# A change to a kernel

A Trainium2 kernel in raw Bass. Each change is traced through the code before it is run; then its result is given, and at the end why.

## The inputs

From the reference program:

~~~python
kernel_name = 'mk_prb_d2_jaxref_r8_6572c2'
~~~

The reference program's inputs, by name, type and shape:

~~~text
L0_attn_u: float32 [2, 1024, 256]
L0_attn_a: float32 [256]
L0_attn_b: float32 [256]
L0_attn_c: float32 [256]
L0_attn_d: float32 [256]
L0_attn_gate_w: float32 [256, 256]
L0_attn_gate_b: float32 [256]
L0_attn_d_lr_u: float32 [256, 4]
L0_attn_d_lr_v: float32 [4, 256]
L0_ffn_W_syn: float32 [1024, 256]
L0_ffn_b_syn: float32 [1024]
L0_ffn_W_out: float32 [256, 1024]
L0_ffn_b_out: float32 [256]
L0_ffn_gamma: float32 [256]
L0_ffn_beta: float32 [256]
L1_attn_Wq: float32 [2048, 256]
L1_attn_Wk: float32 [2048, 256]
L1_attn_Wv: float32 [2048, 256]
L1_attn_Wg: float32 [2048, 256]
L1_attn_Wo: float32 [256, 2048]
L1_attn_Ws1: float32 [16, 256]
L1_attn_Ws2: float32 [1024, 16]
L1_attn_bs2: float32 [1024]
L1_attn_g_norm_weight: float32 [128]
L1_ffn_lut: float32 [16]
L1_ffn_gate_idx: int32 [688, 256]
L1_ffn_up_idx: int32 [688, 256]
L1_ffn_down_idx: int32 [256, 688]
~~~

## The kernel

This version passes the check below. Parts that the changes do not touch are left out, as marked.

~~~python
from contextlib import ExitStack
import numpy as np
import concourse.bass as bass
from concourse import mybir
F32 = mybir.dt.float32
BF16 = mybir.dt.bfloat16
F16 = mybir.dt.float16
I32 = mybir.dt.int32
ALU = mybir.AluOpType
ACT = mybir.ActivationFunctionType
AX = mybir.AxisListType
P = 128
# ... lines 13 to 17 left out
HEADS, DK, M = 16, 128, 64
GH = 4
GROUPS = HEADS // GH
HD = HEADS * DK
NSYN = 1024
KN = NSYN // P
TOPK = max(1, int(NSYN * (1.0 - 0.9)))
ROUNDS = (TOPK + 7) // 8
INTER = 688
KI = (INTER + P - 1) // P
LAST = INTER - (KI - 1) * P
LUT = 16
LN_EPS = 1e-5
CLAMP = 32.0
QK_SCALE = float(DK) ** -0.5
LOW = -3.0e38
LUT_AT = (0, KD * INTER, 2 * KD * INTER)
LUT_END = LUT_AT[2] + KI * D
# ... lines 36 to 47 stand in the diff
X_SCALE = 512.0
W_TOP = 2.0 ** 14
BLOCKS = 8
W_FIRST = ((2, 6), (1, 5), (0, 4), (3, 7))
VZ = GZ = 7
def reached(eng, sem, tile, per_tile, nth):
    value = tile * per_tile + nth
    if isinstance(value, int) and value <= 0:
        return
    eng.wait_ge(sem, value)
def unit(eng, sem, tile, group, nth=1, per_unit=1):
    reached(eng, sem, tile, GROUPS * per_unit, group * per_unit + nth)
def slot(head):
    return 2 * (1 - head % 2) + head // 2
def o_slot(head):
    return 2 * (head % 2) + head // 2
def build(nc, a, out):
    with ExitStack() as ctx:
        def sb(name, shape, dt=F32):
            return ctx.enter_context(nc.sbuf_tensor(name, shape, dt))
        def sem(name):
            return ctx.enter_context(nc.semaphore(name))
        bank = ctx.enter_context(nc.psum_tensor("bank", [P, 8, 512], F32))
# ... lines 71 to 74 left out
        ws2 = sb("ws2", [17, HEADS * M])
# ... lines 76 to 86 left out
        ident = sb("ident", [P, P])
# ... lines 88 to 94 left out
        s_qk = sb("s_qk", [P, HEADS * M])
        s_v = sb("s_v", [P, HEADS // 2, DK])
        csum = sb("csum", [P, HEADS * M])
# ... lines 98 to 128 left out
        qkT = cut(1024)
        v_sb = cut(1024).rearrange("p (b n) -> p b n", b=2)
        es = cut(512).rearrange("p (b n) -> p b n", b=2)
        esT = cut(512).rearrange("p (b n) -> p b n", b=2)
        enz = cut(256)
        am = cut(512)
        wm = cut(512)
        ox = cut(256)
        pr = cut(256)
        pT = cut(256)
        osq = cut(512)
        o_sb = cut(512)
        ogT = cut(512)
        sg = cut(1024).rearrange("p (b n) -> p b n", b=2)
        small = sb("small", [P, 6, GH])
# ... lines 144 to 177 left out
        diag = [x.bitcast(BF16).rearrange("p (k n) -> p k n", k=LUT)
                for x in (s_qk[:, :], s_v[:, :, :].rearrange("p h n -> p (h n)"), csum[:, :])]
# ... lines 180 to 185 left out
        ld_misc = sem("ld_misc")
        ld_gate = sem("ld_gate")
        ld_syn = sem("ld_syn")
        ld_w = [sem(f"ld_w{n}") for n in range(BLOCKS)]
        ld_o = sem("ld_o")
        ld_lut = sem("ld_lut")
        st_xy = sem("st_xy")
        v_stat = sem("v_stat")
        g_rstd = sem("g_rstd")
        v_xn = sem("v_xn")
        t_xn = sem("t_xn")
        c_xn = sem("c_xn")
        t_gate = sem("t_gate")
        c_gate = sem("c_gate")
        v_ug = sem("v_ug")
# ... lines 201 to 206 stand in the diff
        z_hi = sem("z_hi")
        c_rope = sem("c_rope")
        g_lo = sem("g_lo")
        v_lo = sem("v_lo")
        c_hi = sem("c_hi")
        v_scale = sem("v_scale")
        t_max = sem("t_max")
        c_sq = sem("c_sq")
        g_diag = sem("g_diag")
        c_wo = sem("c_wo")
        ld_ident = sem("ld_ident")
        v_idx = sem("v_idx")
        v_deff = sem("v_deff")
        t_y = sem("t_y")
# ... lines 221 to 238 left out
        z_sb = sem("z_sb")
# ... lines 240 to 264 left out
        v_sg = sem("v_sg")
        p_qkT = sem("p_qkT")
        c_qkT = sem("c_qkT")
        p_cs = sem("p_cs")
        c_cs = sem("c_cs")
        v_enz = sem("v_enz")
        p_esT = sem("p_esT")
        c_esT = sem("c_esT")
        p_a = sem("p_a")
        v_a = sem("v_a")
        p_ok = sem("p_ok")
        p_su = sem("p_su")
        v_su = sem("v_su")
        v_soft = sem("v_soft")
        c_soft = sem("c_soft")
        p_pT = sem("p_pT")
        c_pT = sem("c_pT")
        p_w2 = sem("p_w2")
# ... lines 283 to 291 stand in the diff
        p_s2 = sem("p_s2")
        v_s2 = sem("v_s2")
        p_wo = sem("p_wo")
        v_fin = sem("v_fin")
        p_gate = sem("p_gate")
        p_up = sem("p_up")
        c_fth = sem("c_fth")
        v_f = sem("v_f")
        st_out = sem("st_out")
        block = ctx.enter_context(nc.Block())
        def apart(eng):
            eng.sem_inc(spare, 1)
        def tiles(eng, step):
            for g in range(GROUPS):
# ... lines 306 to 322 left out
        def _(sp):
# ... lines 324 to 326 left out
            sp.dma_start(ident[:], a["ident"]).then_inc(ld_ident, 16)
# ... lines 328 to 381 left out
            def step(i, g):
                now, nxt, prv, prv2, tile1, tile2 = parts(i, g)
                if g == 0 and tile2:
# ... lines 385 to 390 left out
                if g == 2 and tile2:
# ... lines 392 to 400 left out
        def _(pe):
            def mm(o, lhsT, rhs, start, stop):
                return pe.matmul(o, lhsT, rhs, start=start, stop=stop)
            def l0_xnT(j):
                reached(pe, z_xn, j, 1, 1)
                for k in range(KD):
                    ins = pe.transpose(bank[:, 5, k * P:(k + 1) * P], xn[:, k * P:(k + 1) * P], ident[:])
                ins.then_inc(z_t, 1)
            def l0_z(j):
                reached(pe, z_part, j, 5, 5)
                for c in range(2):
# ... lines 412 to 414 left out
                    for s in range(3):
                        for k in range(KD):
                            ins = mm(bank[:, Z_BANKS[c], :], x_part[:, s, k * P:(k + 1) * P], t_syn[:, k, c * 512:(c + 1) * 512], n == 0, n == 5)
                            n += 1
                    ins.then_inc(z_mm, 1)
            def l0_hT(j):
                reached(pe, z_hid, j, 1, 1)
                for n in range(KN):
                    ins = pe.transpose(bank[:, 5 + n // 4, (n % 4) * P:(n % 4 + 1) * P], zw[:, n * P:(n + 1) * P], ident[:])
                ins.then_inc(z_hT, 1)
            def l0_out(j):
                reached(pe, z_hc, j, 1, 1)
                for n in range(KN):
                    ins = mm(bank[:, 3, 0:D], hT[:, n, :], t_out[:, n, :], n == 0, n == KN - 1)
                ins.then_inc(z_out, 1)
            def l0_xT(j):
                reached(pe, z_v, j, VZ, VZ)
                for k in range(KD):
                    ins = pe.transpose(bank[:, 3, k * P:(k + 1) * P], norm[:, k * P:(k + 1) * P], ident[:])
                ins.then_inc(z_x2t, 1)
            pe.wait_ge(ld_ident, 32)
            for n in range(8):
                k, q = n // 4, n % 4
                for t in range(4):
                    pe.wait_ge(v_xn, 4 * q + t + 1)
                    ins = pe.transpose(bank[:, n, t * P:(t + 1) * P], xn_all[:, 4 * q + t, k * P:(k + 1) * P], ident[:])
# ... lines 441 to 444 left out
            mm(bank[:, 7, 0:2], ones_m, scales[:, 0:2], True, True).then_inc(t_tern, 1)
            pe.wait_ge(ld_gate, 64)
            for n in range(8):
# ... lines 448 to 450 left out
                for k in range(KD):
                    ins = mm(bank[:, n, :], gate_wT[:, k, e * P:(e + 1) * P], xnT_all[:, k, c * 512:(c + 1) * 512], k == 0, k == KD - 1)
                ins.then_inc(t_gate, 1)
            def table(*steps):
                for m in steps:
# ... lines 456 to 464 left out
                    for s in range(3):
                        for c in range(3):
                            lo, hi = c * 512, min(w, (c + 1) * 512)
                            ins = mm(bank[:, first + c, 0:hi - lo], diag[s][:, k, :], hot[:, k % 2, lo:hi],
                                     k == 0 and s == 0, k == LUT - 1 and s == 2)
                    ins.then_inc(t_hot, 1)
            def y_back(*pairs):
                for n in pairs:
                    if n > 1:
                        pe.wait_ge(v_xy, n - 1)
                    for t in range(2):
                        tile = 2 * n + t
                        for k in range(KD):
                            pe.wait_ge(v_scan, Y_STEPS * (2 * (tile // SEQ_TILES) + k + 1))
                            ins = pe.transpose(bank[:, 6 + n % 2, t * D + k * P:t * D + (k + 1) * P], ys[:, k, tile * P:(tile + 1) * P], ident[:])
# ... lines 480 to 483 left out
            for k in range(KD):
                ins = mm(bank[0:4, 3, 0:NB], lr_u[:, k, :], u_sum[:, k, :], k == 0, k == KD - 1)
            ins.then_inc(t_lr, 1)
            pe.wait_ge(c_lr, 1)
            for k in range(KD):
                ins = mm(bank[:, 4, k * NB:(k + 1) * NB], lr_v[:, k * P:(k + 1) * P], r42, True, True)
# ... lines 490 to 494 left out
            reached(pe, z_sb, 0, 2, 2)
# ... lines 496 to 505 left out
            mm(bank[:, 4, 0:BLOCKS], ones_m, w_sq, True, True).then_inc(t_max, 1)
# ... lines 507 to 520 left out
            def project(o, m, g):
                n = 0
                for xs, ws in ((0, 0), (0, 1), (1, 0)):
                    for k in range(KD):
                        b = KD * m + k
                        ins = mm(o, x_f16[:, xs, k * P:(k + 1) * P], w_f16[:, b // 4 * 4 + (b + 1) % 4, ws, g * 512:(g + 1) * 512], n == 0, n == 5)
                        n += 1
                return ins
            def step(i, g):
                now, nxt, prv, prv2, tile1, tile2 = parts(i, g)
                n1, p1, p2 = (g + 1) % GROUPS, (g - 1) % GROUPS, (g - 2) % GROUPS
                if now:
                    unit(pe, g_rope, i, g, 2, 2)
                    for h in range(2 * GH):
                        ins = pe.transpose(bank[:, h // GH, (h % GH) * P:(h % GH + 1) * P], qk[:, h * P:(h + 1) * P], ident[:])
                    ins.then_inc(p_qkT, 1)
                    unit(pe, c_es, i, g)
                    if g == 0:
                        reached(pe, reset_qk, i, 2, 2)
                    if g == 2 and tile1:
                        reached(pe, z_v, i + 1, VZ, 1)
                    mm(bank[:, 3, 0:256], tri[:], es[:, g % 2, :], True, False)
                    mm(bank[:, 3, 0:256], last_row[:], csum[:, g * 256:(g + 1) * 256], False, True).then_inc(p_cs, 1)
                if prv:
                    unit(pe, v_soft, i, g - 1, N_SOFT, N_SOFT)
                    unit(pe, v_s2, i, g - 2)
                    if g == 1 and tile2:
                        reached(pe, z_c, i + 2, 1, 1)
# ... lines 549 to 565 stand in the diff
                    reached(pe, v_f, i, V_F, 0)
                    for c in range(KI):
                        r = P if c < KI - 1 else LAST
                        ins = mm(bank[:, 2, 0:D], f_th[0:r, c, :], w_down[0:r, c, :], False, False)
                    ins.then_inc(p_down, 1)
                if g == 0 and now:
                    ffn(w_gate, 0, p_gate)
                if g == 3 and now:
                    ffn(w_up, 0, p_up)
                if now:
                    unit(pe, v_sg, i, g)
# ... lines 577 to 584 stand in the diff
                    if p2 == 0:
                        reached(pe, v_fin, i, 1, 0)
                    for h in range(GH):
# ... lines 588 to 600 stand in the diff
                    for k in range(KD):
                        ins = mm(bank[0:16, 3, 0:P], ws1[:, k, :], xT[:, k, :], k == 0, k == KD - 1)
                    ins.then_inc(p_s1, 1)
                if nxt:
                    if g == 0:
                        reached(pe, v_f, i, V_F, V_F // 2)
                    if g == 3:
                        reached(pe, v_f, i, V_F, V_F)
                    project(bank[:, 0, :], 0, n1)
                    project(bank[:, 1, :], 1, n1).then_inc(p_qk, 1)
                if now:
                    unit(pe, v_a, i, g)
                    unit(pe, v_su, i, g - GROUPS)
                    for h in range(GH):
                        s = (GH * g + h) * M
# ... lines 616 to 621 stand in the diff
                    ins.then_inc(p_su, 1)
                if prv:
                    unit(pe, v_w2, i, g - 1)
                    unit(pe, v_s2, i, g - 1 - GROUPS)
                    if g == 1:
                        reached(pe, reset_v, i, 1, 1)
                    if now:
                        unit(pe, c_v, i, g)
                    else:
                        unit(pe, c_v, i, g - 1)
                    for h in range(GH):
                        lo, q, w = (h % 2) * M, h // 2, slot(h) * P
                        o = bank[:, 6 + h % 2, q * P:(q + 1) * P]
                        mm(o, wm[:, w:w + P], v_sb[:, p1 % 2, h * P:(h + 1) * P], True, False)
                        ins = mm(o, pT[lo:lo + M, q * P:(q + 1) * P], s_v[lo:lo + M, 2 * p1 + q, :], False, True)
                    ins.then_inc(p_o, 1)
                if nxt:
                    if g == 3:
                        reached(pe, c_s1, i + 1, 1, 1)
# ... lines 641 to 647 stand in the diff
                        unit(pe, v_su, i, g)
                    for h in range(GH):
                        lo, q = (h % 2) * M, h // 2
                        ins = mm(bank[lo:lo + M, 5, q * P:(q + 1) * P], es[:, p1 % 2, h * M:(h + 1) * M], v_sb[:, p1 % 2, h * P:(h + 1) * P], True, True)
                    ins.then_inc(p_s2, 1)
                if nxt:
                    if now:
# ... lines 655 to 661 stand in the diff
                if g == 0 and tile2:
                    if prv:
                        unit(pe, v_s2, i, g - 1)
                    else:
                        unit(pe, v_su, i, g)
# ... lines 667 to 673 stand in the diff
                        unit(pe, c_v, i, g + 1)
                        l0_z(i + 2)
                    if tile1:
                        unit(pe, v_sc, i, g + 1)
                        l0_out(i + 1)
            def ffn(w, first, done):
                for c in range(KI):
                    r = P if c < KI - 1 else LAST
                    for k in range(KD):
                        ins = mm(bank[0:r, first + c // 3, (c % 3) * P:(c % 3 + 1) * P], w[:, k, c * P:c * P + r], xT[:, k, :], k == 0, k == KD - 1)
                ins.then_inc(done, 1)
            step(0, -1)
            tiles(pe, step)
        @block.scalar
        def _(act):
            def copy(o, i_, scale=1.0):
                return act.activation(o, i_, ACT.Copy, scale=scale)
            for n in range(8):
                act.wait_ge(t_xn, n + 1)
                copy(xnT_all[:, n // 4, (n % 4) * 512:(n % 4 + 1) * 512], bank[:, n, :]).then_inc(c_xn, 1)
            act.wait_ge(ld_gate, 64)
            act.activation(aa, cols[:, 0, :], ACT.Tanh).then_inc(c_aa, 1)
            for n in range(8):
                e = n // 4
                act.wait_ge(t_gate, n + 1)
                act.activation(ug[:, e, (n % 4) * 512:(n % 4 + 1) * 512], bank[:, n, :], ACT.Sigmoid,
                               bias=cols[:, 4, e:e + 1]).then_inc(c_gate, 1)
            act.wait_ge(t_lr, 1)
            copy(r42, bank[0:4, 3, 0:NB]).then_inc(c_lr, 1)
            def l0_xnT(j):
                reached(act, z_t, j, 1, 1)
                reached(act, z_part, j, 5, 0)
                copy(xnT[:], bank[:, 5, 0:D]).then_inc(z_c, 1)
            def l0_hT(j):
                reached(act, z_hT, j, 1, 1)
                copy(hT, bank[:, 5:7, :]).then_inc(z_hc, 1)
            def l0_xT(j):
                reached(act, z_x2t, j, 1, 1)
                reached(act, p_up, j, 1, 0)
                copy(xT[:], bank[:, 3, 0:D]).then_inc(z_x2, 1)
                unit(act, p_g, j, 0, 0)
                unit(act, p_v, j, 0, 0)
                copy(x_f16[:, 0, :], bank[:, 3, 0:D], X_SCALE).then_inc(z_hi, 1)
            def table(n):
                at, w = LUT_PARTS[n]
                act.wait_ge(t_hot, LUT * (n + 1))
                for c in range(3):
                    lo, hi = c * 512, min(w, (c + 1) * 512)
                    copy(w_lut[:, at + lo:at + hi], bank[:, (0 if n % 2 == 0 else 3) + c, 0:hi - lo], 0.5 if n == 2 else 1.0).then_inc(c_lut, 1)
            def squares(done, *blocks):
                for n, b in enumerate(blocks, done):
# ... lines 725 to 728 left out
                    act.activation(arena[:, 1024:3072], src, ACT.Square, accum_out=w_sq[:, b:b + 1]).then_inc(c_sq, 1)
# ... lines 730 to 736 left out
            def w_high(n):
                for b in W_FIRST[n]:
# ... lines 739 to 741 left out
                    if b < 4:
                        act.activation(w_f16[:, (b + 1) % 4, 0, :], src, ACT.Copy, scale=w_scale).then_inc(c_hi, 1)
                    else:
                        act.activation(src, src, ACT.Copy, scale=w_scale).then_inc(c_scaled, 1)
                        act.wait_ge(c_scaled, n + 1)
                        copy(w_f16[:, 4 + (b + 1) % 4, 0, :], src).then_inc(c_hi, 1)
            act.wait_ge(v_scale, 8)
            w_high(0)
            w_high(1)
            act.activation(rope_tab[:], rope_tab[:], ACT.Copy, scale=unscale).then_inc(c_rope, 1)
            l0_hT(0)
            w_high(2)
            act.wait_ge(ld_o, 16)
            wo_flat = wo[:, :, :].rearrange("p h n -> p (h n)")
            act.activation(wo_flat, wo_flat, ACT.Copy, scale=half_norm).then_inc(c_wo, 1)
            w_high(3)
            table(2)
            l0_xT(0)
            def step(i, g):
                now, nxt, prv, prv2, tile1, tile2 = parts(i, g)
                p1 = (g - 1) % GROUPS
                if now:
# ... lines 764 to 784 stand in the diff
                    for r, b, lo, w, k0 in F_PARTS:
                        act.activation(f_th[0:r, k0:k0 + w // P, :].rearrange("p k t -> p (k t)"), bank[0:r, b, lo:lo + w],
                                       ACT.Tanh, scale=0.5).then_inc(c_fth, 1)
                if g == 3 and tile1:
                    l0_xT(i + 1)
                if (g == 3 and tile1) or g == -1:
                    reached(act, p_s1, i + 1 if g == 3 else i, 1, 1)
# ... lines 792 to 805 stand in the diff
                    unit(act, p_v, i, g + 1)
                    unit(act, p_s2, i, g - 1)
                    act.activation(v_sb[:, (g + 1) % 2, :], bank[:, 7, :], ACT.Copy, scale=unscale).then_inc(c_v, 1)
                if g == 1 and tile1:
# ... lines 810 to 816 stand in the diff
            step(0, -1)
            tiles(act, step)
        @block.vector
        def _(dve):
            tt, ts, stt = dve.tensor_tensor, dve.tensor_scalar, dve.scalar_tensor_tensor
            def l0_xn(j):
                reached(dve, l_x, j, 16, 16)
                reached(dve, z_t, j, 1, 0)
                reached(dve, z_xnb, j, 1, 0)
                ts(xn[:], x_in[:], mean1[:, bass.ds(j, 1), 0:1].rearrange("p a b -> p (a b)"), rstd1[:, bass.ds(j, 1)], ALU.subtract, ALU.mult).then_inc(z_xn, 1)
            def l0_zsb(j):
                reached(dve, z_hid, j, 1, 0)
                for c in range(2):
                    reached(dve, z_mm, j, 2, c + 1)
                    stt(z[:, c * 512:(c + 1) * 512], bank[:, Z_BANKS[c], :], scales[:, 2:3], b_syn[:, c * 512:(c + 1) * 512], ALU.mult, ALU.add).then_inc(z_sb, 1)
            def l0_top(j, steps):
                for n in steps:
                    r, strike = n // 2, n % 2
                    if n == 0:
                        reached(dve, z_sb, j, 2, 2)
                    else:
                        reached(dve, z_top, j, N_TOP, n)
# ... lines 839 to 847 left out
            def l0_hidden(j):
                reached(dve, z_top, j, N_TOP, N_TOP - 1)
                k = TOPK - 8 * (ROUNDS - 1) - 1
                ts(thr[:], top8[:, (ROUNDS - 1) % 2, k:k + 1], 0.0, None, ALU.max).then_inc(z_top, 1)
                reached(dve, z_top, j, N_TOP, N_TOP)
                stt(zw, z, thr[:, 0:1], z, ALU.is_ge, ALU.mult).then_inc(z_hid, 1)
            def l0_norm(j, part):
                par = j % 2
                if part == 0:
# ... lines 857 to 859 left out
                    stt(norm[:], bank[:, 3, 0:D], scales[:, 3:4], xn_b[:], ALU.mult, ALU.add).then_inc(z_v, 1)
# ... lines 861 to 865 left out
                elif part == 1:
                    reached(dve, z_g, j, GZ, 2)
                    ts(norm[:], norm[:], mv[:, 0, 0:1], rs[:, 0, 1:2], ALU.subtract, ALU.mult).then_inc(z_v, 1)
# ... lines 869 to 876 left out
                else:
                    reached(dve, z_g, j, GZ, 7)
                    x = x1[:, bass.ds(par, 1), :].rearrange("p a d -> p (a d)")
                    ts(norm[:], x, mv[:, 1, 0:1], rs[:, 1, 1:2], ALU.subtract, ALU.mult).then_inc(z_v, 1)
# ... lines 881 to 891 left out
            dve.tensor_copy(ident_b[:], ident[:]).then_inc(v_const, 1)
            dve.tensor_copy(lut_b[:, 0, :], lut[:, 0, :]).then_inc(v_lut, 1)
            for s in (1, 2):
                dve.wait_ge(v_lut, 2 * s - 1)
                tt(lut[:, s, :], lut[:, s - 1, :], lut_b[:, s - 1, :], ALU.subtract).then_inc(v_lut, 1)
# ... lines 897 to 899 left out
            for t in range(TILES):
                ts(xn_all[:, t, :], x_all[:, t, :], mean1[:, t, 0:1], rstd1[:, t:t + 1], ALU.subtract, ALU.mult).then_inc(v_xn, 1)
# ... lines 902 to 904 left out
            dve.tensor_reduce(scales[:, 0:1], syn_flat, AX.X, ALU.add, apply_absolute_value=True).then_inc(v_tern, 1)
            dve.tensor_reduce(scales[:, 1:2], out_flat, AX.X, ALU.add, apply_absolute_value=True).then_inc(v_tern, 1)
            dve.wait_ge(t_tern, 1)
            ts(scales[:, 2:4], bank[:, 7, 0:2], 1.0 / (NSYN * D), None, ALU.mult).then_inc(v_tern, 1)
            dve.wait_ge(v_tern, 3)
            ts(scales[:, 4:6], scales[:, 2:4], 1e-8, 0.5, ALU.add, ALU.mult).then_inc(v_tern, 1)
            dve.wait_ge(v_tern, 4)
            ts(scales[:, 6:8], scales[:, 4:6], -1.0, None, ALU.mult).then_inc(v_tern, 1)
# ... lines 913 to 915 left out
            stt(t_syn[:, :, :].rearrange("p k n -> p (k n)"), syn_flat, scales[:, 4:5], tern_tmp, ALU.is_gt, ALU.subtract).then_inc(v_tern, 1)
# ... lines 917 to 919 left out
            stt(out_flat, out_flat, scales[:, 5:6], tern_tmp, ALU.is_gt, ALU.subtract).then_inc(v_tern, 1)
# ... lines 921 to 934 left out
            for n in range(4):
# ... lines 936 to 938 left out
                tt(r, r, xnT_all[:, e, s * T:(s + 1) * T], ALU.mult).then_inc(v_ug, 1)
# ... lines 940 to 942 left out
            dve.tensor_reduce(u_sum, ug.rearrange("p k (s t) -> p k s t", s=NB), AX.X, ALU.add).then_inc(v_ug, 1)
# ... lines 944 to 947 left out
            dve.reciprocal(col_t[:, 1, :], col_t[:, 0, :]).then_inc(v_ug, 1)
            dve.wait_ge(v_ug, 7)
            tt(col_t[:, 2, :], aa, col_t[:, 1, :], ALU.mult).then_inc(v_ug, 1)
            tt(col_t[:, 3, :], cols[:, 1, :], cols[:, 2, :], ALU.mult).then_inc(v_ug, 1)
# ... lines 952 to 955 left out
            for s in range(NB):
                for e in range(KD):
# ... lines 958 to 961 left out
                    ts(b_r, u_r, col_t[:, 3, e:e + 1], None, ALU.mult).then_inc(v_scan, 1)
                    dve.wait_ge(v_scan, n + 1)
                    ts(b_r[:, 0:1], b_r[:, 0:1], col_t[:, 2, e:e + 1], None, ALU.mult).then_inc(v_scan, 1)
                    one_hot(m)
                    dve.wait_ge(v_scan, n + 2)
                    dve.tensor_tensor_scan(y_r, aa[:, e:e + 1].to_broadcast([P, T]), b_r, 0.0, ALU.mult, ALU.add).then_inc(v_scan, 1)
                    one_hot(m + 1)
                    if n == 0:
                        dve.wait_ge(t_lr, 2)
                        stt(d_eff, bank[:, 4, 0:KD * NB].rearrange("p (k s) -> p k s", k=KD), 1.0 / (T * 4.0),
                            cols[:, 3, :, None].to_broadcast([P, KD, NB]), ALU.mult, ALU.add).then_inc(v_deff, 1)
                        dve.wait_ge(v_deff, 1)
                    dve.wait_ge(v_scan, n + 3)
                    stt(y_r, u_r, d_eff[:, e, s:s + 1], y_r, ALU.mult, ALU.add).then_inc(v_scan, 1)
# ... lines 976 to 980 left out
                    if s == 1:
                        for q in range(4 * e, 4 * e + 4):
                            dve.wait_ge(t_y, q + 1)
                            r = x_all[:, 2 * q:2 * q + 2, :].rearrange("p t d -> p (t d)")
                            tt(r, r, bank[:, 6 + q % 2, :], ALU.add).then_inc(v_xy, 1)
            dve.tensor_copy(idx_b[2], idx_i[:, LUT_AT[2]:LUT_END]).then_inc(v_idx, 1)
            def w_low(n):
# ... lines 988 to 990 left out
                hi, lo = (w_f16[:, (b + 1) % 4, q, :] for q in range(2))
                stt(lo, src, w_scale, hi, ALU.mult, ALU.subtract).then_inc(v_lo, 1)
            def x_low(j):
                reached(dve, z_hi, j, 1, 1)
                stt(x_f16[:, 1, :], bank[:, 3, 0:D], X_SCALE, x_f16[:, 0, :], ALU.mult, ALU.subtract).then_inc(z_lo, 1)
            for n in range(N_TOP - 1):
# ... lines 997 to 1000 left out
                if n == LUT + 7:
                    dve.wait_ge(t_max, 1)
                    dve.tensor_reduce(w_sum, bank[:, 4, 0:BLOCKS], AX.X, ALU.add).then_inc(v_scale, 1)
# ... lines 1004 to 1008 left out
                    dve.reciprocal(w_inv, w_pow).then_inc(v_scale, 1)
                    ts(w_scale, w_pow, W_TOP, None, ALU.mult).then_inc(v_scale, 1)
                    dve.wait_ge(v_scale, 4)
                    ts(unscale, w_inv, 1.0 / (W_TOP * X_SCALE), None, ALU.mult).then_inc(v_scale, 1)
                    dve.wait_ge(v_scale, 6)
                    ts(half_unscale, unscale, 0.5, None, ALU.mult).then_inc(v_scale, 1)
                    dve.wait_ge(v_scale, 7)
                    tt(half_norm, gnorm[:, 0:1], half_unscale, ALU.mult).then_inc(v_scale, 1)
            one_hot(*range(LUT + N_TOP - 1, LUT + TOP0_AT))
# ... lines 1018 to 1029 left out
            x_low(0)
            l0_top(1, range(6, TOP_FIRST))
            def renew(i, states, done):
# ... lines 1033 to 1035 left out
                if isinstance(i, int):
                    if i % SEQ_TILES == 0:
                        zero()
                    else:
                        dve.sem_inc(done, len(states))
                else:
# ... lines 1042 to 1044 left out
                    with dve.Else():
                        dve.sem_inc(done, len(states))
            def rope(i, g):
# ... lines 1048 to 1050 left out
                cos = rope_now[:, None, None, 0:64].to_broadcast([P, 2 * GH, 2, 64])
                sin = rope_now[:, None, None, 64:128].to_broadcast([P, 2 * GH, 2, 64])
                tt(t1.rearrange("p (h a m) -> p h a m", a=2, m=64), v, cos, ALU.mult).then_inc(v_rope, 1)
                tt(t2.rearrange("p (h a m) -> p h a m", a=2, m=64), v[:, :, ::-1, :], sin, ALU.mult).then_inc(v_rope, 1)
            def heads(x, n):
                return x.rearrange("p (h m) -> p h m", h=GH)
            def over(x, n):
                return x[:, :, None].to_broadcast([P, GH, n])
            def step(i, g):
                now, nxt, prv, prv2, tile1, tile2 = parts(i, g)
                p1 = (g - 1) % GROUPS
                j, top = None, []
                if (g in (2, 3) and tile2) or (g in (0, 1) and tile1):
                    j, top = i + (2 if g in (2, 3) else 1), list(range(*TOP_OF[g]))
                def some(n):
                    l0_top(j, top[:n])
                    del top[:n]
                if g == -1:
                    j, top = 1, list(range(TOP_FIRST, TOP_OF[3][1]))
                if g == 2 and tile1:
                    l0_norm(i + 1, 0)
                if g == 2 and tile2:
# ... lines 1073 to 1082 stand in the diff
                        f = f_th[0:r, k0:k0 + w // P, :].rearrange("p k t -> p (k t)")
                        stt(f, f, 1.0, bank[0:r, b, lo:lo + w], ALU.add, ALU.mult).then_inc(v_f, 1)
                if g == 3 and now:
                    for n, (r, b, lo, w, k0) in enumerate(F_PARTS):
                        reached(dve, p_up, i, 1, 1)
                        reached(dve, v_f, i, V_F, 3)
                        f = f_th[0:r, k0:k0 + w // P, :].rearrange("p k t -> p (k t)")
                        tt(f, f, bank[0:r, b, lo:lo + w], ALU.mult).then_inc(v_f, 1)
                if now:
# ... lines 1092 to 1109 stand in the diff
                    if g in (3, -1):
                        reached(dve, rope_ld, i + 1 if g == 3 else i, 1, 1)
                    rope(i, g + 1)
                if now:
                    unit(dve, p_su, i, g)
                    s = s_qk[:, g * 256:(g + 1) * 256]
# ... lines 1116 to 1126 stand in the diff
                    renew(i + 1, [s_qk[:], csum[:]], reset_qk)
                if g == 2 and tile1:
                    l0_norm(i + 1, 1)
                if prv:
                    unit(dve, p_s2, i, g - 1)
                    s = s_v[:, 2 * p1:2 * p1 + 2, :]
                    tt(s, s, bank[:, 5, 0:256].rearrange("p (q n) -> p q n", q=2), ALU.add).then_inc(v_s2, 1)
                if nxt:
                    unit(dve, p_s, i, g + 1)
# ... lines 1136 to 1174 stand in the diff
                if g == 2 and tile1:
                    l0_norm(i + 1, 3)
                if g == -1:
                    dve.wait_ge(t_hot, 3 * LUT)
                    renew(0, [s_qk[:], csum[:]], reset_qk)
                some(len(top))
            step(0, -1)
            tiles(dve, step)
        @block.gpsimd
        def _(pool):
            tt, ts = pool.tensor_tensor, pool.tensor_scalar
            pool.wait_ge(v_stat, 2 * TILES)
            pool.wait_ge(v_const, 1)
            ts(rstd1[:], mean1[:, :, 1], LN_EPS, None, ALU.add).then_inc(g_rstd, 1)
            pool.wait_ge(g_rstd, 1)
            tt(rstd1[:], rstd1[:], half_neg[:], ALU.pow).then_inc(g_rstd, 1)
            def l0_parts(j):
                reached(pool, z_c, j, 1, 1)
                reached(pool, z_mm, j, 2, 0)
                for n in range(5):
# ... lines 1195 to 1199 left out
                    else:
                        ins = tt(xnT[:], xnT[:], x_part[:, n // 2, :], ALU.subtract)
                    ins.then_inc(z_part, 1)
            def l0_xnb(j):
                reached(pool, z_xn, j, 1, 1)
                reached(pool, z_v, j, VZ, 1 - VZ)
                tt(xn_b[:], xn[:], rows[:, 0, :], ALU.add).then_inc(z_xnb, 1)
            def l0_norm(j, part):
                par = j % 2
                n = 0 if part == 0 else 5
                if part != 1:
# ... lines 1211 to 1213 left out
                    ts(rs[:, q, 0:1], mv[:, q, 1:2], LN_EPS, None, ALU.add).then_inc(z_g, 1)
                    reached(pool, z_g, j, GZ, n + 1)
                    tt(rs[:, q, 1:2], rs[:, q, 0:1], half_neg[:, 0:1], ALU.pow).then_inc(z_g, 1)
                else:
                    reached(pool, z_v, j, VZ, 4)
                    tt(norm[:], norm[:], rows[:, 1, :], ALU.mult).then_inc(z_g, 1)
                    reached(pool, z_g, j, GZ, 3)
                    tt(norm[:], norm[:], rows[:, 2, :], ALU.add).then_inc(z_g, 1)
# ... lines 1222 to 1225 left out
                    tt(x, norm[:], xy_in[:], ALU.add).then_inc(z_g, 1)
            pool.wait_ge(v_lut, 5)
            pool.wait_ge(v_const, 4)
            for s in range(3):
                tt(diag[s], ident_b[:, None, :].to_broadcast([P, LUT, P]), lut_b[:, s, :, None].to_broadcast([P, LUT, P]), ALU.mult).then_inc(g_diag, 1)
# ... lines 1231 to 1235 left out
            tt(w_root, w_sum, half_neg[:, 0:1], ALU.pow).then_inc(g_root, 1)
            for n in range(4):
# ... lines 1238 to 1240 left out
                hi, lo = (w_f16[:, 4 + (b + 1) % 4, q, :] for q in range(2))
                tt(lo, src, hi, ALU.subtract).then_inc(g_lo, 1)
# ... lines 1243 to 1249 left out
            def step(i, g):
                now, nxt, prv, prv2, tile1, tile2 = parts(i, g)
                if g == -1:
                    rope_rows(0)
                if g == 3 and tile1:
                    unit(pool, v_rope, i, g, 2, 2)
                    apart(pool)
                    rope_rows(i + 1)
                if g == 1 and tile2:
                    l0_parts(i + 2)
                if g == 2 and tile1:
                    l0_norm(i + 1, 0)
                if nxt:
                    unit(pool, v_rope, i, g + 1, 2, 2)
                    unit(pool, p_su, i, g)
                    tt(half(qk, 0), half(t1, 0), half(t2, 0), ALU.subtract).then_inc(g_rope, 1)
# ... lines 1266 to 1273 stand in the diff
                    unit(pool, g_r, i, g - 1, 1, 2)
                    tt(small[:, 5, :], small[:, 3, :], half_neg[:, 0:GH], ALU.pow).then_inc(g_r, 1)
                if g == 2 and tile1:
                    l0_norm(i + 1, 2)
                if g == 2 and tile2:
                    l0_xnb(i + 2)
            step(0, -1)
            tiles(pool, step)
_OUT = (TILES * P, D)
def kernel(**inputs):
    import numpy as _np
    import concourse.bacc as _bacc
    from concourse import mybir as _mybir
    from concourse.bass_utils import run_bass_kernel_spmd as _run
# ... lines 1288 to 1292 left out
    inv = _np.float32(1.0) / _np.float32(10000.0) ** (_np.arange(0, DK, 2, dtype=_np.float32) / _np.float32(DK))
# ... lines 1294 to 1297 left out
    arrays = {
        "u": arr("L0_attn_u").reshape(TILES * P, D),
        "ident": _np.eye(P, dtype=_np.float32),
# ... lines 1301 to 1304 left out
        "gnorm": arr("L1_attn_g_norm_weight").reshape(DK, 1),
# ... lines 1306 to 1322 left out
        "bs2": arr("L1_attn_bs2").reshape(1, HEADS * M),
# ... lines 1324 to 1334 left out
~~~

## The check

Each version is built for the chip and then run in the instruction-level simulator with its race detector on. The run must end, and the outputs must be finite and agree with the reference within bounds. A version can fail by a data race, a semaphore race, a deadlock, NaN or inf, wrong values, a read of memory that it has not written, or a refusal by the build. The simulator fills memory that was never written with NaN and refuses most reads of bytes that still belong to an earlier tile.

## Change 1, to the kernel above

~~~diff
--- before.py
+++ after.py
@@ -36,12 +36,12 @@
 ARENA = 12544
 MISC = 11
 Y_STEPS = 4
-N_SOFT = 7
+N_SOFT = 4
 N_TOP = 2 * ROUNDS
 LUT_PARTS = ((0, KD * INTER), (KD * INTER, KD * INTER), (2 * KD * INTER, KI * D))
 F_PARTS = ((P, 0, 0, 3 * P, 0), (P, 1, 0, 2 * P, 3), (LAST, 1, 2 * P, P, KI - 1))
 V_F = 2 * len(F_PARTS)
-TOP_OF = {2: (0, 6), 3: (6, 14), 0: (14, 21), 1: (21, N_TOP - 1)}
+TOP_OF = {2: (0, 6), 3: (6, 14), 0: (14, 22), 1: (22, N_TOP - 1)}
 TOP_FIRST = 8
 TOP0_AT = 27
 Z_BANKS = (7, 6)
@@ -201,6 +201,8 @@
         t_lr = sem("t_lr")
         c_lr = sem("c_lr")
         v_scan = sem("v_scan")
+        g_pr = sem("g_pr")
+        g_osg = sem("g_osg")
         c_scaled = sem("c_scaled")
         g_root = sem("g_root")
         z_lo = sem("z_lo")
@@ -283,9 +285,7 @@
         v_w2 = sem("v_w2")
         p_o = sem("p_o")
         c_o = sem("c_o")
-        v_oss = sem("v_oss")
         g_r = sem("g_r")
-        v_og4 = sem("v_og4")
         v_og = sem("v_og")
         p_ogT = sem("p_ogT")
         c_ogT = sem("c_ogT")
@@ -549,17 +549,9 @@
                     for h in range(2):
                         ins = pe.transpose(bank[:, 5, h * P:(h + 1) * P], pr[:, h * P:(h + 1) * P], ident[:])
                     ins.then_inc(p_pT, 1)
-                if prv2:
-                    unit(pe, v_og, i, g - 2)
-                    if g == 2 and tile2:
-                        reached(pe, z_sb, i + 2, 2, 2)
-                    for h in range(GH):
-                        ins = pe.transpose(bank[:, 6, h * P:(h + 1) * P], o_sb[:, o_slot(h) * P:(o_slot(h) + 1) * P], ident[:])
-                    ins.then_inc(p_ogT, 1)
                 if now:
-                    unit(pe, c_cs, i, g)
                     for h in range(2):
-                        ins = pe.transpose(bank[:, 3, h * P:(h + 1) * P], es[:, g % 2, h * P:(h + 1) * P], ident[:])
+                        ins = pe.transpose(bank[:, 5, (2 + h) * P:(3 + h) * P], es[:, g % 2, h * P:(h + 1) * P], ident[:])
                     ins.then_inc(p_esT, 1)
                     unit(pe, c_qkT, i, g, 2, 2)
                 if g == 0 and has_before(i):
@@ -577,8 +569,25 @@
                     for h in range(GH):
                         ins = mm(bank[:, 4, h * P:(h + 1) * P], qkT[:, 512 + h * P:512 + (h + 1) * P], qkT[:, h * P:(h + 1) * P], True, True)
                     ins.then_inc(p_a, 1)
+                if prv2:
+                    unit(pe, v_og, i, g - 2)
+                    if now:
+                        unit(pe, c_cs, i, g)
+                    for h in range(GH):
+                        ins = pe.transpose(bank[:, 3, h * P:(h + 1) * P], o_sb[:, o_slot(h) * P:(o_slot(h) + 1) * P], ident[:])
+                    ins.then_inc(p_ogT, 1)
+                if prv:
+                    unit(pe, c_pT, i, g - 1)
+                    if now:
+                        unit(pe, c_esT, i, g)
+                    if g == 2 and tile2:
+                        reached(pe, z_sb, i + 2, 2, 2)
+                    for h in range(GH):
+                        lo, q = (h % 2) * M, h // 2
+                        ins = mm(bank[:, 6 - h % 2, q * P:(q + 1) * P], esT[lo:lo + M, p1 % 2, q * P:(q + 1) * P], pT[lo:lo + M, q * P:(q + 1) * P], True, True)
+                    ins.then_inc(p_w2, 1)
                 if g == 3 and tile1:
-                    unit(pe, c_esT, i, g)
+                    unit(pe, c_ogT, i, g - 2)
                     l0_xT(i + 1)
                 if prv2:
                     unit(pe, c_ogT, i, g - 2)
@@ -588,13 +597,6 @@
                         ins = mm(bank[:, 2, 0:D], ogT[:, h * P:(h + 1) * P], wo[:, GH * p2 + h, :],
                                  p2 == 0 and h == 0, p2 == GROUPS - 1 and h == GH - 1)
                     ins.then_inc(p_wo, 1)
-                if prv:
-                    unit(pe, c_pT, i, g - 1)
-                    unit(pe, c_ogT, i, g - 2)
-                    for h in range(GH):
-                        lo, q = (h % 2) * M, h // 2
-                        ins = mm(bank[:, 6 - h % 2, q * P:(q + 1) * P], esT[lo:lo + M, p1 % 2, q * P:(q + 1) * P], pT[lo:lo + M, q * P:(q + 1) * P], True, True)
-                    ins.then_inc(p_w2, 1)
                 if (g == 3 and tile1) or g == -1:
                     reached(pe, z_x2, i + 1 if g == 3 else i, 1, 1)
                     reached(pe, z_lo, i + 1 if g == 3 else i, 1, 1)
@@ -616,6 +618,7 @@
                         mm(bank[:, 4, h * M:(h + 1) * M], am[:, h * P:(h + 1) * P], es[:, g % 2, h * M:(h + 1) * M], True, False)
                         ins = mm(bank[:, 4, h * M:(h + 1) * M], qkT[:, h * P:(h + 1) * P], s_qk[:, s:s + M], False, True)
                     ins.then_inc(p_ok, 1)
+                    unit(pe, c_esT, i, g)
                     unit(pe, v_w2, i, g - 1)
                     for h in range(GH):
                         ins = mm(bank[:, 5, h * M:(h + 1) * M], qk[:, 512 + h * P:512 + (h + 1) * P], es[:, g % 2, h * M:(h + 1) * M], True, True)
@@ -641,7 +644,8 @@
                     elif g == -1:
                         reached(pe, c_s1, i, 1, 1)
                     else:
-                        unit(pe, c_esT, i, g)
+                        unit(pe, c_cs, i, g)
+                        unit(pe, c_ogT, i, g - 2)
                     mm(bank[:, 3, 0:256], s16[:], ws2[:, n1 * 256:(n1 + 1) * 256], True, True).then_inc(p_s, 1)
                 if prv:
                     if now:
@@ -655,7 +659,7 @@
                         unit(pe, v_soft, i, g, 1, N_SOFT)
                     project(bank[:, 4, :], 3, n1).then_inc(p_g, 1)
                     if prv:
-                        unit(pe, c_o, i, g - 1, 2, 2)
+                        unit(pe, c_o, i, g - 1, 1, 5)
                     if g == -1:
                         reached(pe, z_sb, 1, 2, 2)
                     project(bank[:, 7, :], 2, n1).then_inc(p_v, 1)
@@ -667,7 +671,7 @@
                     l0_xnT(i + 2)
                 if g == 1:
                     if tile1:
-                        unit(pe, c_o, i, g - 1, 2, 2)
+                        unit(pe, c_o, i, g - 1, 1, 5)
                         unit(pe, v_s2, i, g - 1)
                         l0_hT(i + 1)
                     if tile2:
@@ -764,21 +768,21 @@
                     unit(act, p_qkT, i, g)
                     unit(act, p_ok, i, g - 1)
                     copy(qkT[:, 0:512], bank[:, 0, :]).then_inc(c_qkT, 1)
+                    copy(qkT[:, 512:1024], bank[:, 1, :]).then_inc(c_qkT, 1)
                     unit(act, p_cs, i, g)
                     copy(csum[:, g * 256:(g + 1) * 256], bank[:, 3, 0:256]).then_inc(c_cs, 1)
-                    copy(qkT[:, 512:1024], bank[:, 1, :]).then_inc(c_qkT, 1)
                 if prv:
                     unit(act, p_pT, i, g - 1)
                     unit(act, p_o, i, g - 2)
                     copy(pT, bank[:, 5, 0:256]).then_inc(c_pT, 1)
+                if now:
+                    unit(act, p_esT, i, g)
+                    unit(act, p_w2, i, g - 2)
+                    copy(esT[:, g % 2, :], bank[:, 5, 256:512]).then_inc(c_esT, 1)
                 if prv2:
                     unit(act, p_ogT, i, g - 2)
                     unit(act, p_wo, i, g - 3)
-                    copy(ogT, bank[:, 6, :]).then_inc(c_ogT, 1)
-                if now:
-                    unit(act, p_esT, i, g)
-                    unit(act, p_w2, i, g - 2)
-                    copy(esT[:, g % 2, :], bank[:, 3, 0:256]).then_inc(c_esT, 1)
+                    copy(ogT, bank[:, 3, :]).then_inc(c_ogT, 1)
                 if g == 0 and now:
                     reached(act, p_gate, i, 1, 1)
                     reached(act, p_down, i, 1, 0)
@@ -792,14 +796,20 @@
                     unit(act, p_s, i, g)
                     copy(s16[0:16, :], bank[0:16, 3, 0:P]).then_inc(c_s1, 1)
                 if now:
-                    unit(act, v_soft, i, g, 3, N_SOFT)
-                    act.activation(ox, ox, ACT.Exp).then_inc(c_soft, 1)
+                    unit(act, v_soft, i, g, 2, N_SOFT)
+                    for h in range(GH):
+                        x = ox[:, h * M:(h + 1) * M]
+                        act.activation(x, x, ACT.Exp, bias=small[:, 0, h:h + 1], scale=-1.0, accum_out=small[:, 1, h:h + 1]).then_inc(c_soft, 1)
                 if prv:
                     unit(act, p_o, i, g - 1)
-                    unit(act, v_oss, i, g - 2)
                     unit(act, p_ogT, i, g - 2)
-                    act.activation(osq, bank[:, 6:8, 0:256], ACT.Square).then_inc(c_o, 1)
+                    unit(act, g_r, i, g - 2, 1, 2)
+                    unit(act, c_o, i, g - 2, 5, 5)
                     copy(o_sb, bank[:, 6:8, 0:256]).then_inc(c_o, 1)
+                    unit(act, c_o, i, g - 1, 1, 5)
+                    for w in range(GH):
+                        act.activation(osq[:, w * P:(w + 1) * P], o_sb[:, w * P:(w + 1) * P], ACT.Square,
+                                       accum_out=small[:, 4, w:w + 1]).then_inc(c_o, 1)
                 if nxt:
                     unit(act, v_sc, i, g + 1)
                     act.activation(es[:, (g + 1) % 2, :], es[:, (g + 1) % 2, :], ACT.Exp).then_inc(c_es, 1)
@@ -810,7 +820,7 @@
                     l0_hT(i + 1)
                 if nxt:
                     unit(act, p_g, i, g + 1)
-                    unit(act, v_og, i, g - 1)
+                    unit(act, g_osg, i, g - 1)
                     act.activation(sg[:, (g + 1) % 2, :], bank[:, 4, :], ACT.Tanh, scale=half_unscale).then_inc(c_th, 1)
                 if g == 0 and tile2:
                     l0_xnT(i + 2)
@@ -1073,10 +1083,6 @@
                     l0_zsb(i + 2)
                 if g == 0 and tile2:
                     l0_xn(i + 2)
-                if now:
-                    unit(dve, c_cs, i, g)
-                    unit(dve, v_soft, i, g - 1, N_SOFT, N_SOFT)
-                    dve.reciprocal(enz, csum[:, g * 256:(g + 1) * 256]).then_inc(v_enz, 1)
                 if g == 0 and now:
                     for n, (r, b, lo, w, k0) in enumerate(F_PARTS):
                         reached(dve, c_fth, i, 3, 3)
@@ -1092,18 +1098,22 @@
                     unit(dve, p_a, i, g)
                     unit(dve, p_ok, i, g - 1)
                     tt(heads(am, P), heads(bank[:, 4, :], P), tri[:, None, :].to_broadcast([P, GH, P]), ALU.mult).then_inc(v_a, 1)
-                if g == 3 and tile1:
-                    x_low(i + 1)
                 if prv:
                     unit(dve, p_w2, i, g - 1)
                     unit(dve, p_o, i, g - 2)
                     tt(wm.rearrange("p (b q t) -> p b q t", b=2, q=2), bank[:, 5:7, 0:256].rearrange("p b (q t) -> p b q t", q=2),
                        tri[:, None, None, :].to_broadcast([P, 2, 2, P]), ALU.mult).then_inc(v_w2, 1)
+                if g == 3 and tile1:
+                    x_low(i + 1)
                 if g == 1 and has_before(i):
                     reached(dve, p_wo, i, GROUPS, 0)
                     reached(dve, st_out, i - 1, 16, 0)
                     x = x1[:, bass.ds((i + 1) % 2, 1), :].rearrange("p a d -> p (a d)")
                     tt(o_fin[:], x, bank[:, 2, 0:D], ALU.add).then_inc(v_fin, 1)
+                if now:
+                    unit(dve, c_cs, i, g)
+                    unit(dve, v_soft, i, g - 1, N_SOFT, N_SOFT)
+                    dve.reciprocal(enz, csum[:, g * 256:(g + 1) * 256]).then_inc(v_enz, 1)
                 if g >= 0:
                     some(2)
                 if nxt:
@@ -1116,11 +1126,9 @@
                     tt(s, s, bank[:, 5, 0:256], ALU.add).then_inc(v_su, 1)
                     unit(dve, p_ok, i, g)
                     unit(dve, v_enz, i, g)
-                    stt(ox, bank[:, 4, 0:256], QK_SCALE, enz, ALU.mult, ALU.mult).then_inc(v_soft, 1)
+                    stt(ox, bank[:, 4, 0:256], -QK_SCALE, enz, ALU.mult, ALU.mult).then_inc(v_soft, 1)
                     unit(dve, v_soft, i, g, 1, N_SOFT)
-                    dve.tensor_reduce(small[:, 0, :], heads(ox, M), AX.X, ALU.max).then_inc(v_soft, 1)
-                    unit(dve, v_soft, i, g, 2, N_SOFT)
-                    tt(heads(ox, M), heads(ox, M), over(small[:, 0, :], M), ALU.subtract).then_inc(v_soft, 1)
+                    dve.tensor_reduce(small[:, 0, :], heads(ox, M), AX.X, ALU.min).then_inc(v_soft, 1)
                 if g == 3 and tile1:
                     reached(dve, p_ok, i, GROUPS, GROUPS)
                     reached(dve, c_cs, i, GROUPS, GROUPS)
@@ -1136,39 +1144,27 @@
                     unit(dve, c_es, i, g)
                     unit(dve, p_s2, i, g - 1)
                     ts(es[:, (g + 1) % 2, :], bank[:, 3, 0:256], -CLAMP, CLAMP, ALU.max, ALU.min).then_inc(v_sc, 1)
+                some(1)
                 if g == 1 and tile1:
-                    some(2)
+                    some(len(top))
                     l0_hidden(i + 1)
-                if prv:
-                    unit(dve, c_o, i, g - 1, 1, 2)
-                    dve.tensor_reduce(small[:, 4, :], heads(osq, DK), AX.X, ALU.add).then_inc(v_oss, 1)
                 if now:
-                    unit(dve, c_soft, i, g)
-                    dve.tensor_reduce(small[:, 1, :], heads(ox, M), AX.X, ALU.add).then_inc(v_soft, 1)
-                    unit(dve, v_soft, i, g, 4, N_SOFT)
+                    unit(dve, c_soft, i, g, GH, GH)
                     dve.reciprocal(small[:, 2, :], small[:, 1, :]).then_inc(v_soft, 1)
-                    tt(ox, ox, enz, ALU.mult).then_inc(v_soft, 1)
-                    unit(dve, v_soft, i, g, 6, N_SOFT)
-                    unit(dve, p_pT, i, g - 1)
-                    tt(heads(pr, M), heads(ox, M), over(small[:, 2, :], M), ALU.mult).then_inc(v_soft, 1)
+                    unit(dve, v_soft, i, g, 3, N_SOFT)
+                    unit(dve, g_pr, i, g)
+                    tt(heads(pr, M), heads(pr, M), over(small[:, 2, :], M), ALU.mult).then_inc(v_soft, 1)
                 if g == 2 and tile1:
                     l0_norm(i + 1, 2)
-                if prv:
-                    unit(dve, g_r, i, g - 1, 2, 2)
-                    unit(dve, v_sg, i, g - 1)
-                    unit(dve, c_o, i, g - 1, 2, 2)
-                    for h in range(GH):
-                        w = o_slot(h)
-                        o = o_sb[:, w * P:(w + 1) * P]
-                        ins = stt(o, o, small[:, 5, w:w + 1], sg[:, p1 % 2, h * P:(h + 1) * P], ALU.mult, ALU.mult)
-                        ins.then_inc(v_og4, 1)
-                    unit(dve, v_og4, i, g - 1, 4, 4)
-                    dve.sem_inc(v_og, 1)
                 some(1)
                 if nxt:
                     unit(dve, c_th, i, g + 1)
                     r = sg[:, (g + 1) % 2, :]
                     stt(r, r, 1.0, bank[:, 4, :], ALU.add, ALU.mult).then_inc(v_sg, 1)
+                if prv:
+                    unit(dve, g_r, i, g - 1, 2, 2)
+                    unit(dve, g_osg, i, g - 1)
+                    tt(heads(o_sb, P), heads(o_sb, P), over(small[:, 5, :], P), ALU.mult).then_inc(v_og, 1)
                 if g == 0 and now:
                     reached(dve, v_s2, i, GROUPS, 0)
                     renew(i, [s_v[:]], reset_v)
@@ -1266,8 +1262,15 @@
                     tt(half(qk, 1), half(t1, 1), half(t2, 1), ALU.add).then_inc(g_rope, 1)
                 if g == 2 and tile1:
                     l0_norm(i + 1, 1)
+                if now:
+                    unit(pool, c_soft, i, g, GH, GH)
+                    unit(pool, p_pT, i, g - 1)
+                    tt(pr, ox, enz, ALU.mult).then_inc(g_pr, 1)
                 if prv:
-                    unit(pool, v_oss, i, g - 1)
+                    unit(pool, c_o, i, g - 1, 5, 5)
+                    unit(pool, v_sg, i, g - 1)
+                    o = o_sb.rearrange("p (b q n) -> p b q n", b=2, q=2)
+                    tt(o, o, sg[:, (g - 1) % 2, :].rearrange("p (q b n) -> p b q n", b=2, q=2), ALU.mult).then_inc(g_osg, 1)
                     unit(pool, v_og, i, g - 2)
                     apart(pool)
                     ts(small[:, 3, :], small[:, 4, :], 1.0 / DK, LN_EPS, ALU.mult, ALU.add).then_inc(g_r, 1)
~~~

### Trace

1. Hunks in order.
- Constants: `N_SOFT` 7 to 4; the `TOP_OF` split moves from 21 to 22.
- Semaphores: `g_pr` and `g_osg` added; `v_oss` and `v_og4` removed.
- PE: the `esT` transposes move from bank 3 to bank 5, columns 256:512, and lose the `c_cs` wait.
- PE: the `ogT` transposes move later, from bank 6 to bank 3; the `p_w2` block (banks 5 and 6) follows them; `l0_xT` waits on `c_ogT`.
- PE: the old `p_w2` block is removed; `p_su` gains a `c_esT` wait; `p_s` waits on `c_cs` and `c_ogT`; two `c_o` waits become (1 of 5).
- ACT: copies reordered; `esT` read from bank 5, `ogT` from bank 3; Exp per head with bias and `accum_out`; `o_sb` copy, then four Squares with `accum_out`; `c_th` waits on `g_osg`.
- DVE: `enz` and `x_low` move later; negated scale and min reduce; shorter softmax; `some` calls; one `o_sb` multiply.
- Pool: new `pr = ox * enz` and `o_sb * sg`.

2. Counts. `unit` waits for `tile*4*per_unit + group*per_unit + nth`. `v_soft` gets four increments per unit (stt, min, reciprocal, `pr` multiply), matching `N_SOFT = 4`. `c_soft` gets 4 and is waited at (4, 4). `c_o` gets 1 + 4 = 5; tile 0, group 0 gives 1 after the copy and 5 after the Squares. `TOPK` = 102, `ROUNDS` = 13, `N_TOP` = 26; g = 1 has steps 22, 23, 24, consumed by `some(2)` and `some(1)` before `l0_hidden`. The semaphore total is unchanged.

3. Values. `ox` = -s; the min is -max(s); `Exp(-1.0*ox + bias)` = exp(s - max s). `pr` = `ox*enz`, then times 1/sum, as before. `o_slot(h) = 2*(h%2) + h//2`, so slot 2b+q holds head 2q+b; `sg` viewed as `"p (q b n) -> p b q n"` gives head 2q+b at (b, q). `small[:, 4, w]` and `small[:, 5, :]` are both indexed by slot. The arithmetic matches.

4. Legality. Pool touches `pr`, `ox`, `enz`, `o_sb`, `sg`, all SBUF, so no PSUM operand reaches GpSimd. The Exp bias is an fp32 `[P, 1]` slice. Transposes of 128 columns at 256:384 and 384:512 stay inside one 512-column bank. No buffer grows.

5. Bank 5, new writer against earlier users. The `esT` transposes of step g follow, under `prv`, the waits on `v_soft` (g-1), `v_s2` (g-2) and `z_c` at g = 1. The `c_esT` read of step g-1 is waited by PE before `p_su` of step g-1. `l0_hT` fills bank 5 at the end of g = 1, and `l0_out` then waits on `z_hc`. For step (0, 0) the prologue's bank-5 lines are left out. In the printed lines the earlier users are ordered.

6. Bank 5, new writer against the `pT` copy. Question: can ACT read bank 5 while PE writes it? PE in a step with `prv` and `now`, such as tile 0, g = 1:
- `pe.transpose(bank[:, 5, h * P:(h + 1) * P], pr...)` twice, `ins.then_inc(p_pT, 1)`, so `p_pT` = 1.
- Directly after, with no wait: `pe.transpose(bank[:, 5, (2 + h) * P:(3 + h) * P], es...)` twice, then `p_esT` = 2.

ACT in the same step: `unit(act, p_pT, i, g - 1)` (value 1), `unit(act, p_o, i, g - 2)` (value 0, skipped), `copy(pT, bank[:, 5, 0:256])`. Its earlier waits are `p_qkT`, `p_ok` (g-1) and `p_cs`, all incremented by PE work ahead of the `pT` transposes. The wait `unit(act, p_esT, i, g)` stands after the `pT` copy. PE waits on `c_pT` only in the `p_w2` block, well after the `esT` transposes. So the ACT read of columns 0:256 is released at the moment PE's next writes to columns 256:512 of the same bank run, all 128 partitions on both sides. The Trainium skill, "PSUM — Partial Sum Buffer", states that two engines on one bank and quadrant collide even on disjoint columns, and that PSUM is to be guarded by bank and not by address. Nothing orders this pair. A middle step (tile 1, g = 2: `p_pT` = 6, `p_esT` = 7) and the last `now` step have the same shape. Before the change these transposes went to bank 3 behind `c_cs`. This is an unordered bank conflict on every step with both `prv` and `now`.

7. Bank 5, later users. `p_w2` waits on `c_pT` (g-1) and `c_esT` (g); `p_su` waits on `c_esT` and `v_w2`. Both ACT reads finish before those writes.

8. Bank 3. `ogT` transposes wait on `c_cs` (g). `l0_xT` at g = 3 waits on `c_ogT` (g-2); the `p_s1` matmuls follow `z_x2` and `z_lo`; `p_s` waits on `c_cs` and `c_ogT`. The next `p_cs` follows `c_es`, which follows the `v_sc` read, and `z_v` at g = 2. Each write has its reader's wait in front of it.

9. Banks 6 and 7. The `o_sb` copy is now the only PSUM reader of the `p_o` result, so `c_o` (1 of 5) suffices for `project(bank[:, 7, :]...)` and `l0_hT`, and PE has passed it before the next `p_w2`. The `z_sb` wait moved with the first bank-6 writer to `p_w2` at g = 2.

10. SBUF hazards. `small[:, 0]` and `ox` are read by ACT after `v_soft` (2 of 4). DVE rewrites `ox` after it has waited on `g_pr` of the previous unit; `enz` waits on `v_soft` (g-1, 4), which follows `g_pr`. Pool writes `pr` after `p_pT` (g-1); DVE scales it after `g_pr` and `v_soft` 3. The Squares wait on `c_o` (1 of 5) and write `small[:, 4]` after `g_r` (g-2, 1). Pool multiplies `o_sb` after `c_o` 5 and `v_sg`; DVE follows on `g_osg` and `g_r`; the next copy waits on `p_ogT`. The Tanh overwrites `sg[(g+1)%2]`, the slot of g-1, after `g_osg` (g-1). The removed `v_oss` and `v_og4` waits all have replacements.

11. Cycles. ACT's order `pT`, `esT`, `ogT` matches PE's order. `p_ogT` needs `v_og` (g-2) from the end of DVE's previous step. `g_pr` needs `c_soft`, which needs `v_soft` 2, issued before DVE waits on `g_pr`. `c_th` needs `g_osg`, which needs `c_o` 5, earlier on ACT. At g = 2 Pool's `l0_norm(…, 1)` needs `z_v` 4; the lines that raise it are partly left out, and DVE's part 1 precedes its `g_pr` wait. No cycle shows in the printed lines.

12. Weighing. Counts, values, operands and the other buffers close on quoted waits. One fault remains: step 6, the ACT copy of `pT` from bank 5 against PE's `esT` transposes into bank 5. The missing order holds on every schedule and is first met at tile 0, g = 1. The bytes are disjoint, so the fault is one of bank and not of address. The forecast is a data race in the form of a PSUM bank conflict.

Verdict before the run: it fails with a data race (chance of passing: 17 in 100).

### Result

The version failed with a data race.

~~~text
PsumBankConflict: PSUM bank conflict (core 0): Activation READ(bank) and the earlier PE WRITE(bank) both use PSUM bank 5, partitions 0-31, and nothing orders them: the earlier instruction is PE instruction #672 and engine Activation is only synchronized with PE instructions through #670.
Prior Instruction I-1002 :  PE Matmult out=[dt.float32@bank_set+2944:[[4096, 128], [1, 128]]] in=[dt.float32@ident_set:[[128, 128], [1, 128]], dt.float32@arena_set+6528:[[12544, 128], [1, 128]]] start_tensor_calc=True stop_tensor_calc=True is_transpose=True tile_size=(128, 128) tile_position=(0, 0)  update:S[p_esT]++1
Current Instruction I-3005 : ACT Activation wait:S[p_pT]>=1 out=[dt.float32@arena_set+8960:[[12544, 128], [1, 256]]] in=[dt.float32@bank_set+2560:[[4096, 128], [1, 256]], 0, 1, 0] func=ActivationFunctionType.Copy  update:S[c_pT]++1
~~~

## Trying a fix

Step 6 found it: Activation I-3005, released by `p_pT` >= 1, is ordered through PE #670, while I-1002, PE #672, raises `p_esT` after writing bank 5. The `pT` copy must also wait for `p_esT` whenever `now` holds.

~~~diff
--- before.py
+++ after.py
@@ -774,4 +774,6 @@
                 if prv:
                     unit(act, p_pT, i, g - 1)
+                    if now:
+                        unit(act, p_esT, i, g)
                     unit(act, p_o, i, g - 2)
                     copy(pT, bank[:, 5, 0:256]).then_inc(c_pT, 1)
~~~

ACT now reads `pT` after both pairs of transposes, and PE's next bank-5 writes in `p_w2` already wait for `c_pT` and `c_esT`. No count changes. PE waits for nothing between raising `p_pT` and `p_esT`, so the added wait closes no cycle; a drain step without `now` skips it. The risk is a second fault hidden behind this stop, in the reordered banks 3 and 6 or a left-out line; the printed waits make a pass likely. Chance of passing: 82 in 100.

The patched version passed the check.

The pass confirms that with the added wait in place the simulator finds no conflict (the patched version was not run on a chip). The patch cures the fault. It gives up only the chance of the `pT` copy running beside the `es` transposes; the transposes stay in bank 5. In steps with `prv` and `now`, the later `unit(act, p_esT, i, g)` repeats a wait already met. The printed lines show no second place to mend.

## Why change 1 failed

The rule comes from the Trainium skill, "PSUM — Partial Sum Buffer": two engines on one bank and quadrant collide even at disjoint columns, so PSUM is guarded by bank and quadrant, not by address. Before the change, the `esT` transposes wrote bank 3 behind `c_cs`, away from the `pT` copy. A chip would be harmed whenever the two overlap: that page reports a collision error and mostly wrong data for the reader (not run).

The trace in hindsight. Step 6 decided it, and its middle values 4+1+1 = 6 and 4+2+1 = 7 recount. Step 7 holds: the waits on `c_pT` and `c_esT` stand as quoted. Steps 5 and 7 do not list DVE's read of `bank[:, 5, 0:256]` (`v_su`, unit g-1), which the `pT`, `esT` and `p_w2` writes must also follow. With `prv` and `now`, PE waits on it with `unit(pe, v_su, i, g)` late in the previous step, and the patched version shows no conflict there in the simulator. Step 9 names the direct wait on `c_o`, which stands under `nxt`; after a step with `prv` and without `nxt`, the next `p_w2` follows the `o_sb` copy through `v_og` instead. Steps 5 (prologue use of bank 5) and 11 (`z_v` 4) rested on left-out lines; the patched version's pass settles both for the simulator. No second fault showed.

To carry over. When a change packs a second PE output into spare columns of a PSUM bank, check that every ScalarE or VectorE access to that bank is ordered, before or after, against each PE write to the same bank and quadrant, including writes to other columns.
